# APPNP graph propagation with edge attention, layer normalisation and GELU output

A Trainium2 kernel in raw Bass, and a series of changes to it. Each change is traced through the code, then its result is given.

The kernel runs as a row of phases. In the phases printed, each engine has its own instruction stream, and semaphores order the streams; the `Chain` helper counts an engine's own instructions on one semaphore. `slots_phase` zeroes the edge lists in DRAM, packs one key per edge and stores the keys. `adjacency_phase` gathers key rows, builds one-hot tiles on the vector engine, multiplies them into four PSUM tiles, and lets the scalar engine evict them to `out8[b]` and row counts to `part[b]`, which are copied to `sums` to decide whether the dense path is allowed. `appnp_phase` runs ten propagation steps, either with dense matrices in `NB` buffers ordered by `loaded[b]` and `summed[b]` or with gathers, and chunks of edges pass through `stage[b]` from `fetch` to `fill` to `scatter`. Later phases read the scattered lists to form attention weights, window sums and the normalised output.

## The inputs

The reference program's inputs, by name, type and shape:

~~~text
x: float32 [6250, 128]
src: int32 [106250]
dst: int32 [106250]
edge_attr_128: float32 [106250, 128]
L1_gnn_W_att_w: float32 [256]
L1_gnn_W_att_b: float32 [1]
~~~

## The kernel

This version passes the check below. Parts that the changes do not touch are left out, as marked.

~~~python
import concourse.bass as bass
from concourse import mybir
from contextlib import ExitStack, contextmanager
P = 128
FINE = 8
KEY_ROWS = 3
SRC_BITS = 13
MOST_EQUAL = 15.0
STEPS = 10
ALPHA = 0.1
SLOPE = 0.2
EPS = 1e-5
BIG = 1e30
ONE, SCORE, DST1, SRC1, SRC = 128, 129, 130, 131, 132
ROW = 133
FP32, FP16, BF16 = mybir.dt.float32, mybir.dt.float16, mybir.dt.bfloat16
FP8, I32, U32, U16, U8 = mybir.dt.float8e4, mybir.dt.int32, mybir.dt.uint32, mybir.dt.uint16, mybir.dt.uint8
ALU = mybir.AluOpType
ACT = mybir.ActivationFunctionType
X = mybir.AxisListType.X
XY = mybir.AxisListType.XY
class Shapes:
# ... lines 23 to 38 left out
class Chain:
    def __init__(self, eng, sem):
        self.eng, self.sem, self.n = eng, sem, 0
    def add(self, ins):
        ins.then_inc(self.sem, 1)
        self.n = self.n + 1
    def wait(self):
        self.eng.wait_ge(self.sem, self.n)
    def link(self, ins):
        self.add(ins)
        self.wait()
    @contextmanager
    def loop(self, trips, per):
# ... lines 52 to 69 left out
def scratch(nc, name, shape, dtype):
    return nc.dram_tensor(name, shape, dtype)
# ... lines 72 to 84 left out
def slots_phase(nc, s, c, k, src, dst, att_w, att_b):
    ctx = ExitStack()
    with ctx:
        def sb(name, shape, dt):
            return ctx.enter_context(nc.sbuf_tensor(name, shape, dt))
        def sem(name):
            return ctx.enter_context(nc.semaphore(name))
        EP, ET, W = s.EP, s.ET, s.W
# ... lines 93 to 98 left out
        count = sb("count", [EP, ET], FP32)
        slot = [sb("slot_d", [EP, ET], FP32), sb("slot_s", [EP, ET], FP32)]
        own = sb("own_order", [EP, ET], FP32)
        tail = sb("tail_keys", [1, s.KR * P - s.edges], I32)
        key = sb("keys", [EP, ET], I32)
        total = [sb("tot_d", [P, W], FP32), sb("tot_s", [P, W], FP32)]
        accum = sb("accum", [P, 1], FP32)
# ... lines 106 to 128 left out
        ps_deg = ctx.enter_context(nc.psum_tensor("ps_deg", [P, 512], FP32))
        ps = [ctx.enter_context(nc.psum_tensor(f"ps_tot{i}", [P, 512], FP32)) for i in range(4)]
        loaded, consts, own_dve, hots, hist, summed, totals = (
            sem("sl_loaded"), sem("sl_consts"), sem("sl_dve"), sem("sl_hots"), sem("sl_hist"),
            sem("sl_summed"), sem("sl_totals"))
        stored, keyed, degs = sem("sl_stored"), sem("sl_keyed"), sem("sl_degs")
        memd = sem("sl_memd")
        zeros = sb("zeros", [P, s.CAP * ROW], FP32)
        blank, zeroed = sem("sl_blank"), sem("sl_zeroed")
        lists = [k["list"][n].rearrange("(w p q) f -> w p (q f)", p=P, q=s.CAP) for n in range(2)]
        block = ctx.enter_context(nc.Block())
        @block.scalar
        def _(eng):
            eng.wait_ge(blank, 1)
            with eng.Fori(0, W) as w:
                for n in range(2):
                    eng.dma_start(lists[n][bass.ds(w, 1), :, :].squeeze(0), zeros[:, :]).then_inc(zeroed, 16)
            eng.wait_ge(zeroed, 16 * 2 * W)
        @block.sync
        def _(eng):
            eng.wait_ge(memd, 1)
# ... lines 150 to 155 left out
            eng.dma_start(c["we"][:, :], w2[1:2, :].broadcast_to([P, P])).then_inc(loaded, 16)
            eng.dma_start(c["b"][:, :], att_b.rearrange("(a n) -> a n", a=1).broadcast_to([P, 1])).then_inc(loaded, 16)
            eng.wait_ge(keyed, 1)
            flat = k["keys"].rearrange("r c -> (r c)")
            eng.dma_start(flat[0:s.edges].rearrange("(p t) -> p t", t=ET), key[:, :]).then_inc(stored, 16)
            eng.dma_start(flat[s.edges:s.KR * P].rearrange("(a n) -> a n", a=1), tail[:, :]).then_inc(stored, 16)
            eng.wait_ge(stored, 32)
        @block.gpsimd
        def _(eng):
            def iota(out, pattern, base, mult):
# ... lines 166 to 180 left out
        N_CONSTS = 13
        @block.vector
        def _(eng):
            ch = Chain(eng, own_dve)
            eng.memset(ends[0][:, ET:ET + 1], 1 << SRC_BITS).then_inc(memd, 1)
            eng.memset(k["spare_row"][:, :], 0)
            eng.memset(zeros[:, :], 0.0).then_inc(blank, 1)
            ch.add(eng.memset(c["ones"][:, :], 1.0))
            ch.add(eng.memset(ones_e[:, :], 1.0))
            ch.add(eng.memset(k["flags"][:, :], 0.0))
# ... lines 191 to 217 left out
            ch.link(eng.tensor_scalar(key[:, :], ends[0][:, 0:ET], SRC_BITS, None, ALU.logical_shift_left))
            eng.tensor_tensor(key[:, :], key[:, :], ends[1][:, 0:ET], ALU.bitwise_or).then_inc(keyed, 1)
            ch.link(eng.tensor_tensor(count[:, :], ends[0][:, 0:ET], ends[0][:, 1:ET + 1], ALU.is_gt))
            ch.link(eng.tensor_reduce(most[0:EP, 0:1], count[:, :], X, ALU.add))
# ... lines 222 to 228 left out
            with ch.loop(n_ch, 0) as i:
                for b in range(2):
# ... lines 231 to 235 left out
                    eng.tensor_tensor(hot_hi[:, b, :, :], wrow16[0:EP, :].unsqueeze(1).broadcast_to([EP, s.CH, W]),
                                      window[0][cols].unsqueeze(2).broadcast_to([EP, s.CH, W]),
                                      ALU.is_equal).then_inc(hots, 1)
            eng.wait_ge(summed, 2)
            for n in range(2):
                ch.add(eng.tensor_tensor(first[n][:, :], ps[0][:, n * W:(n + 1) * W], winbase[:, :], ALU.add))
# ... lines 242 to 262 left out
            eng.tensor_copy(k["deg0"][:, :], ps_deg[:, 0:W]).then_inc(degs, 1)
            eng.wait_ge(summed, 3)
            ch.link(eng.tensor_tensor(at8[:, 0:W], ps[3][:, 0:W], wstart[:, 0:W], ALU.add))
            ch.link(eng.tensor_tensor(at8[:, :], at8[:, :], mask8[:, :], ALU.mult))
            ch.link(eng.tensor_reduce(start8[:, :], at8[:, :].rearrange("p (g w) -> p g w", w=8), X, ALU.add))
            ch.link(eng.tensor_copy(start8i[:, :], start8[:, :]))
            ch.link(eng.tensor_scalar(row8i[:, :], start8i[:, :], 7, None, ALU.logical_shift_right))
            ch.link(eng.tensor_copy(rowf[:, :], row8i[:, :]))
            for r in range(KEY_ROWS):
                ch.add(eng.tensor_scalar(k["keyrow"][:, r, :], rowf[:, :], float(r), None, ALU.add))
            ch.link(eng.tensor_copy(c8[:, :], ps[3][:, W:2 * W]))
            ch.link(eng.tensor_reduce(k["most8"][:, :], c8[:, :], X, ALU.max))
        @block.tensor
        def _(eng):
            eng.sem_inc(hist, 2)
            eng.wait_ge(totals, 1)
            for n in range(2):
                eng.matmul(ps[0][:, n * W:(n + 1) * W], c["before"][:, :], total[n][:, :], start=True, stop=True)
                eng.matmul(ps[1][:, n * W:(n + 1) * W], c["ones"][:, :], total[n][:, :], start=True, stop=True)
            eng.matmul(ps[2][:, 0:1], c["ones"][:, :], most[:, 0:1], start=True, stop=True).then_inc(summed, 2)
            n_ch = ET // (2 * s.CH)
            def chunk(b, n, first, last):
                eng.wait_ge(hots, 2 * n + 2)
                for t in range(s.CH):
                    m = eng.matmul(ps_deg[:, 0:W], hot_lo[:, b, t, :], hot_hi[:, b, t, :],
                                   start=first and t == 0, stop=last and t == s.CH - 1)
                m.then_inc(hist, 1)
# ... lines 290 to 299 left out
            eng.matmul(ps[3][:, 0:W], below[:, :], k["deg0"][:, :], start=True, stop=True)
            eng.matmul(ps[3][:, W:2 * W], group[:, :], k["deg0"][:, :], start=True, stop=True).then_inc(summed, 1)
def credit(eng, k, row, sem):
    eng.dma_start(k["spare"][row:row + 1, :], k["spare_row"][0:1, :]).then_inc(sem, 16)
def kept(nc, sb, s):
    k = {}
# ... lines 306 to 322 left out
    k["spare_row"] = sb("k_spare", [1, 16], I32)
    k["dense"] = sb("k_dense", [P, 1], I32)
    k["by_window"] = sb("k_by_window", [P, 1], I32)
    k["keys"] = scratch(nc, "edge_keys", [s.KR, P], I32).ap()
    return k
def of_edges(nc, sb, s, k):
    k["slot"] = [sb("k_slot_d", [s.EP, s.ET], I32), sb("k_slot_s", [s.EP, s.ET], I32)]
    k["end1"] = [sb("k_dst1", [s.EP, s.ET], FP32), sb("k_src1", [s.EP, s.ET], FP32)]
    k["src_i"] = sb("k_src_i", [s.EP, s.ET], I32)
def adjacency_phase(nc, s, c, k):
    ctx = ExitStack()
    with ctx:
        def sb(name, shape, dt):
            return ctx.enter_context(nc.sbuf_tensor(name, shape, dt))
        def sem(name):
            return ctx.enter_context(nc.semaphore(name))
        W, FG, FC, R = s.W, s.FG, s.FC, KEY_ROWS
        RING = 4
        G = P // FINE
        NK = FG * R * P
# ... lines 343 to 359 left out
        psum = [ctx.enter_context(nc.psum_tensor(f"a_ps{i}", [P, 512], FP32)) for i in range(RING)]
        pst = [ctx.enter_context(nc.psum_tensor(f"a_pst{i}", [P, 512], FP32)) for i in range(2)]
# ... lines 362 to 369 left out
        def windows(eng, body):
            if W > 1:
                with eng.Fori(0, W // 2) as i:
                    for b in range(2):
                        body(2 * i + b, b, i)
            if W % 2:
                body(W - 1, 0, W // 2)
        @block.gpsimd
        def _(eng):
            eng.iota(cols[:, :], [[1, FC]], base=0, channel_multiplier=0,
                     allow_small_or_imprecise_dtypes=True).then_inc(consts, 1)
            eng.iota(row16[:, :], [[1, P]], base=0, channel_multiplier=0,
                     allow_small_or_imprecise_dtypes=True).then_inc(consts, 1)
            for g in range(FG):
                for r in range(R):
                    eng.indirect_dma_start(
                        key[:, g, r, :], None, k["keys"],
                        bass.IndirectOffsetOnAxis(ap=k["keyrow"][:, r, g:g + 1], axis=0)).then_inc(gathered, 16)
            eng.wait_ge(most_ready, 1)
            eng.partition_all_reduce(allmost[:, :], most[:, :], P, bass.bass_isa.ReduceOp.max).then_inc(most_all, 1)
        @block.vector
        def _(eng):
# ... lines 392 to 397 left out
            ch.link(eng.tensor_scalar(flat(tmp), flat(key), P - 1, None, ALU.bitwise_and))
            eng.tensor_copy(flat(lowf), flat(tmp)).then_inc(ready, 1)
            ch.link(eng.tensor_scalar(flat(key), flat(key), 7, None, ALU.logical_shift_right))
            eng.wait_ge(ready, 1)
            ch.add(eng.tensor_copy(flat(column), flat(key)))
            for g in range(FG):
                ch.add(eng.tensor_scalar(node[:, g, :, :], node[:, g, :, :], k["base8"][:, g:g + 1], None,
                                         ALU.subtract))
            ch.wait()
            ch.add(eng.tensor_scalar(flat(inside), flat(node), 0.0, None, ALU.is_ge))
            ch.link(eng.scalar_tensor_tensor(flat(column), flat(column), float(FINE), flat(node), ALU.mult, ALU.add))
            ch.link(eng.scalar_tensor_tensor(flat(inside), flat(node), float(FINE - 1), flat(inside),
                                             ALU.is_le, ALU.mult))
            ch.link(eng.tensor_scalar(flat(inside), flat(inside), -1024.0, 1024.0, ALU.mult, ALU.add))
            eng.tensor_tensor(flat(column), flat(column), flat(inside), ALU.add).then_inc(ready, 1)
            eng.wait_ge(consts, 2)
            eng.wait_ge(copied, 2 + len(turns))
            def body(j, b, visit):
                for g in range(G):
                    n = j * G + g
                    r0 = g % RING
                    eng.wait_ge(built, n + 1)
                    for r in range(R):
                        eng.tensor_scalar(hot_low[:, r0, r, :], row16[:, :], turned[0][:, r, bass.ds(n, 1)], None,
                                          ALU.is_equal)
                        ins = eng.tensor_scalar(hot_col[:, r0, r, :], cols[:, :], turned[1][:, r, bass.ds(n, 1)],
                                                None, ALU.is_equal)
                    ins.then_inc(hot, 1)
            windows(eng, body)
            eng.wait_ge(summed, W)
            ch.add(eng.tensor_reduce(most[:, 0:1], sums[:, :], X, ALU.max))
            eng.tensor_copy(most[:, 1:2], k["most8"][:, :]).then_inc(most_ready, 1)
            eng.wait_ge(most_all, 1)
            ch.link(eng.tensor_scalar(most[:, 2:3], allmost[:, 0:1], MOST_EQUAL, None, ALU.is_le))
            ch.link(eng.tensor_scalar(most[:, 3:4], allmost[:, 1:2], float((R - 1) * P), None, ALU.is_le))
            ch.link(eng.tensor_tensor(most[:, 2:3], most[:, 2:3], most[:, 3:4], ALU.mult))
            ch.link(eng.tensor_tensor(most[:, 2:3], most[:, 2:3], k["flags"][:, 2:3], ALU.mult))
            ch.link(eng.tensor_copy(k["dense"][:, :], most[:, 2:3]))
# ... lines 436 to 443 left out
            def body(j, b, visit):
                for g in range(G):
                    n = j * G + g
                    eng.wait_ge(hot, n + 1)
                    eng.wait_ge(evicted, n + 1)
                    for r in range(R):
                        m = eng.matmul(psum[g % RING][:, 0:FC], hot_low[:, g % RING, r, :], hot_col[:, g % RING, r, :],
                                       start=r == 0, stop=r == R - 1)
                    m.then_inc(built, 1)
            windows(eng, body)
        @block.scalar
        def _(eng):
            eng.sem_inc(copied, 2)
            for i, (g, r, n) in enumerate(turns):
                eng.wait_ge(turn, i + 1)
                eng.copy(turned[n][:, r, g * P:(g + 1) * P], pst[i % 2][:, 0:P]).then_inc(copied, 1)
            eng.sem_inc(evicted, RING)
            def body(j, b, visit):
                eng.wait_ge(stored[b], 16 * visit)
                eng.wait_ge(summed, j)
                for g in range(G):
                    n = j * G + g
                    eng.wait_ge(built, RING + n + 1)
                    eng.sem_inc(begun, 1)
                    eng.activation(out8[b][:, :, FINE * g:FINE * (g + 1)],
                                   psum[g % RING][:, 0:FC].rearrange("p (w f) -> p w f", f=FINE), ACT.Copy,
                                   accum_out=part[b][:, g:g + 1], saturate=False).then_inc(evicted, 1)
                eng.wait_ge(evicted, RING + (j + 1) * G)
                eng.copy(sums[:, bass.ds(j * G, G)], part[b][:, :]).then_inc(summed, 1)
            windows(eng, body)
        @block.sync
        def _(eng):
            def body(j, b, visit):
                eng.wait_ge(evicted, RING + (j + 1) * G)
                eng.dma_start(k["adj"][bass.ds(j, 1), :, :].squeeze(0),
                              out8[b][:, :, :].rearrange("p w n -> p (w n)").bitcast(U32)).then_inc(stored[b], 16)
            windows(eng, body)
            for b in range(2):
                eng.wait_ge(stored[b], 16 * ((W + 1 - b) // 2))
def load_nodes(eng, s, tile, x, done):
    full, rest = s.nodes // P, s.nodes % P
    eng.dma_start(tile[:, 0:full, :], x[0:full * P, :].rearrange("(w p) f -> p w f", p=P)).then_inc(done, 16)
    if rest:
        eng.dma_start(tile[0:rest, full, :], x[full * P:s.nodes, :]).then_inc(done, 16)
    return 32 if rest else 16
def prepare_phase(nc, s, c, k, v, x):
    ctx = ExitStack()
    with ctx:
        def sb(name, shape, dt):
            return ctx.enter_context(nc.sbuf_tensor(name, shape, dt))
        def sem(name):
            return ctx.enter_context(nc.semaphore(name))
        W = s.W
# ... lines 497 to 507 left out
        def _(eng):
            eng.wait_ge(blank, 1)
            counts[0] = load_nodes(eng, s, z, x, loaded)
        @block.scalar
        def _(eng):
            eng.activation(k["root"][:, :], k["deg"][:, :], ACT.Sqrt).then_inc(rooted, 1)
        @block.gpsimd
        def _(eng):
            eng.wait_ge(part, 1)
            eng.partition_all_reduce(power[:, :], most[:, :], P, bass.bass_isa.ReduceOp.max).then_inc(whole, 1)
        @block.vector
        def _(eng):
            ch = Chain(eng, own_dve)
            eng.memset(z[:, W - 1, :], 0.0).then_inc(blank, 1)
            ch.link(eng.reciprocal(k["keep"][:, :], k["deg"][:, :]))
            ch.add(eng.tensor_scalar(k["keep"][:, :], k["keep"][:, :], 1.0 - ALPHA, None, ALU.mult))
# ... lines 524 to 526 left out
            ch.link(eng.tensor_tensor(z[:, :, :], z[:, :, :], wide(inv_root), ALU.mult))
            eng.tensor_reduce(most[:, :], z[:, :, :], XY, ALU.max, apply_absolute_value=True).then_inc(part, 1)
            eng.wait_ge(whole, 1)
            bits, sbits = power[:, :].bitcast(I32), scale[:, :].bitcast(I32)
# ... lines 531 to 539 left out
def appnp_phase(nc, s, c, k, v, edge_rows):
    ctx = ExitStack()
    with ctx:
        def sb(name, shape, dt):
            return ctx.enter_context(nc.sbuf_tensor(name, shape, dt))
        def sem(name):
            return ctx.enter_context(nc.semaphore(name))
        W, CAP = s.W, s.CAP
        NB = max([b for b in range(3, 8) if W % b == 0] or [4])
# ... lines 549 to 552 left out
        psum = [ctx.enter_context(nc.psum_tensor(f"z_ps{b}", [P, 512], FP32)) for b in range(NB)]
# ... lines 554 to 562 left out
        psg = ctx.enter_context(nc.psum_tensor("g_ps", [P, 512], FP32))
        EP, rounds = s.EP, W // NB
        ES = s.ET // STEPS
        CHUNKS = rounds // 2 * 2 + 1
# ... lines 567 to 575 left out
        begun_p, freed = sem("sc_begun_p"), sem("sc_freed")
        most_ready, most_all, stage_dve, filled, begun, ones_set = (
            sem("sc_most"), sem("sc_most_all"), sem("sc_dve"), sem("sc_filled"), sem("sc_begun"), sem("sc_ones"))
        fetched = [sem(f"sc_fetched{b}") for b in range(2)]
        scattered = sem("sc_scattered")
        edges = edge_rows.rearrange("(p t) f -> p t f", t=s.ET)
        g_saved, g_meta, g_rows, g_hot, g_sum, g_used, g_done, g_own, g_begun = (
            sem("ge_saved"), sem("ge_meta"), sem("ge_rows"), sem("ge_hot"), sem("ge_sum"), sem("ge_used"),
            sem("ge_done"), sem("ge_own"), sem("ge_begun"))
        block = ctx.enter_context(nc.Block())
        def is_dense(eng):
            return eng.value_load(k["dense"][0:1, 0:1], min_val=0, max_val=1) == 1
        def which_chunk(pair, par, half, u):
            step, i, n = pair * 2 + par, half * 2 + u, par * CHUNKS + u
            return step * CHUNKS + i, step * ES + i * stride, n % 2, pair * CHUNKS + half + n // 2
        def steps(eng, body, chunk=None):
            with eng.Fori(0, STEPS // 2) as pair:
                for par in range(2):
                    step = pair * 2 + par
                    def one_chunk(half, u, size):
                        if chunk:
                            chunk(*which_chunk(pair, par, half, u), size)
                    def nb_windows(i):
                        for b in range(NB):
                            body(step, par, i * NB + b, b, step * visits[b] + i)
                    if rounds > 1:
                        with eng.Fori(0, rounds // 2) as half:
                            for u in range(2):
                                one_chunk(half, u, stride)
                                nb_windows(half * 2 + u)
                    one_chunk(CHUNKS // 2, 0, last)
                    if rounds % 2:
                        nb_windows(rounds - 1)
                    for b in range(W % NB):
                        body(step, par, W - W % NB + b, b, step * visits[b] + rounds)
        def edge_chunks(eng, chunk):
            with eng.Fori(0, STEPS // 2) as pair:
                for par in range(2):
                    if CHUNKS > 1:
                        with eng.Fori(0, CHUNKS // 2) as half:
                            for u in range(2):
                                chunk(*which_chunk(pair, par, half, u), stride)
                    chunk(*which_chunk(pair, par, CHUNKS // 2, 0), last)
        def fetch(eng, n, first, b, visit, size):
            eng.wait_ge(freed, n + 1)
            eng.dma_start(stage[b][:, 0:size, 0:P], edges[:, bass.ds(first, size), :]).then_inc(fetched[b], 16)
        def fill(eng, n, first, b, visit, size):
            cols = slice(None), bass.ds(first, size)
            now = stage[b][:, 0:size, :]
            ch = Chain(eng, stage_dve)
            ch.n = n * 3 + 1
            ch.wait()
            eng.wait_ge(freed, n + 1)
            eng.sem_inc(begun, 1)
            for side in range(2):
                eng.tensor_copy(place[b][:, side, 0:size], k["slot"][side][cols])
                eng.tensor_copy(now[:, :, DST1 + side], k["end1"][side][cols])
            eng.tensor_copy(now[:, :, SRC].bitcast(I32), k["src_i"][cols])
            eng.wait_ge(fetched[b], 16 * (visit + 1))
            ch.link(eng.tensor_tensor(product[:, 0:size, :], now[:, :, 0:P],
                                      c["we"][0:EP, :].unsqueeze(1).broadcast_to([EP, size, P]), ALU.mult))
            eng.tensor_reduce(now[:, :, SCORE], product[:, 0:size, :], X, ALU.add).then_inc(filled, 1)
            eng.wait_ge(filled, n + 1)
            ch.link(eng.tensor_reduce(chunk_most[:, :], now[:, :, SCORE], X, ALU.max, apply_absolute_value=True))
            ch.add(eng.tensor_tensor(most[0:EP, :], most[0:EP, :], chunk_most[:, :], ALU.max))
        def scatter(eng, n, first, b, visit, size):
            eng.wait_ge(filled, n + 1)
            eng.sem_inc(begun_p, 1)
            for e in range(size):
                for side in range(2):
                    eng.indirect_dma_start(
                        k["list"][side], bass.IndirectOffsetOnAxis(ap=place[b][:, side, e:e + 1], axis=0),
                        stage[b][:, e, :], None).then_inc(scattered, 16)
            eng.wait_ge(scattered, 2 * 16 * (first + size))
            eng.sem_inc(freed, 1)
        def chunks(eng, body, step_start=lambda step: None):
            with eng.Fori(0, STEPS) as step:
                step_start(step)
# ... lines 654 to 657 left out
        def _(eng):
            with eng.If(is_dense(eng)):
                def body(step, par, j, b, visit):
                    eng.wait_ge(summed[b], visit + 1)
                    eng.dma_start(matrix[b][:, :, :].rearrange("p w n -> p (w n)").bitcast(U32),
                                  k["adj"][bass.ds(j, 1), :, :].squeeze(0)).then_inc(loaded[b], 16)
                steps(eng, body, lambda *chunk: fetch(eng, *chunk))
            with eng.Else():
                edge_chunks(eng, lambda *chunk: fetch(eng, *chunk))
                eng.wait_ge(freed, 2 + STEPS * CHUNKS)
                listed = k["list"][0].rearrange("(w p q) f -> w p q f", p=P, q=CAP)
                def step_start(step):
                    eng.wait_ge(g_done, step * W + 1)
                    eng.dma_start(k["z_rows"].rearrange("(w p) f -> p w f", p=P), z[:, :, :]).then_inc(g_saved, 16)
                def body(step, ck, q):
                    eng.wait_ge(g_saved, 16 * (step + 1))
                    eng.wait_ge(g_used, q + 1)
                    eng.dma_start(meta[:, :, :], listed[bass.ds(ck, 1), :, :, DST1:SRC + 1].squeeze(0))\
                       .then_inc(g_meta, 16)
                chunks(eng, body, step_start)
        @block.gpsimd
        def _(eng):
            eng.sem_inc(freed, 2)
            edge_chunks(eng, lambda *chunk: scatter(eng, *chunk))
            with eng.If(is_dense(eng)):
                eng.drain()
            with eng.Else():
                def body(step, ck, q):
                    eng.wait_ge(g_meta, 16 * (q + 1))
                    eng.sem_inc(g_begun, 1)
                    for t in range(CAP):
                        eng.indirect_dma_start(gathered[:, t, :], None, k["z_rows"], bass.IndirectOffsetOnAxis(
                            ap=meta[:, t, 2:3].bitcast(I32), axis=0)).then_inc(g_rows, 16)
                chunks(eng, body)
                eng.wait_ge(g_rows, 16 * CAP * STEPS * W * W)
            eng.wait_ge(most_ready, 1)
            eng.partition_all_reduce(all_most[:, :], most[:, :], P, bass.bass_isa.ReduceOp.max).then_inc(most_all, 1)
        @block.tensor
        def _(eng):
# ... lines 697 to 700 left out
            with eng.If(is_dense(eng)):
                def body(step, par, j, b, visit):
                    eng.wait_ge(updated, step * W + 1)
                    eng.wait_ge(loaded[b], 16 * (visit + 1))
                    eng.wait_ge(added[b], visit + 1)
                    out = psum[b][:, 0:2 * P]
                    eng.matmul(out, c["ident16"][:, :], pieces[par][:, bass.ds(j, 1), :].squeeze(1),
                               start=True, stop=False)
                    for w in range(W):
                        m = eng.matmul(out, matrix[b][:, w, :], pieces[par][:, w, :], start=False, stop=w == W - 1)
                    m.then_inc(summed[b], 1)
                steps(eng, body)
            with eng.Else():
                def body(step, ck, q):
                    eng.wait_ge(g_hot, q + 1)
                    eng.wait_ge(g_rows, 16 * CAP * (q + 1))
                    for t in range(CAP):
                        m = eng.matmul(psg[:, 0:P], hot[:, t, :], gathered[:, t, :], start=t == 0, stop=t == CAP - 1)
                    m.then_inc(g_sum, 1)
                chunks(eng, body)
        @block.scalar
        def _(eng):
            with eng.If(is_dense(eng)):
                def body(step, par, j, b, visit):
                    eng.wait_ge(summed[b], visit + 2)
                    eng.wait_ge(added[b], visit + 1)
                    eng.activation(part[b][:, :], psum[b][:, P:2 * P], ACT.Copy,
                                   scale=k["keep"][:, bass.ds(j, 1)]).then_inc(scaled, 1)
                steps(eng, body)
            with eng.Else():
                eng.drain()
        @block.vector
        def _(eng):
            eng.memset(most[:, :], 0.0).then_inc(stage_dve, 1)
            for b in range(2):
                eng.memset(stage[b][:, :, ONE:ONE + 1], 1.0)
            eng.sem_inc(own_dve, 1)
            with eng.If(is_dense(eng)):
                def body(step, par, j, b, visit):
                    n = step * W + j
                    now = z[:, bass.ds(j, 1), :].squeeze(1)
                    new = pieces[1 - par][:, bass.ds(j, 1), :].squeeze(1)
                    eng.wait_ge(scaled, n + 1)
                    eng.scalar_tensor_tensor(now, psum[b][:, 0:P], k["keep"][:, bass.ds(j, 1)], part[b][:, :],
                                             ALU.mult, ALU.add).then_inc(added[b], 1)
                    eng.wait_ge(added[b], visit + 2)
                    eng.tensor_tensor(now, now, z01[:, bass.ds(j, 1), :].squeeze(1), ALU.add).then_inc(own_dve, 1)
                    eng.wait_ge(own_dve, 2 * n + 2)
                    eng.tensor_copy(new[:, 0:P], now).then_inc(own_dve, 1)
                    eng.wait_ge(own_dve, 2 * n + 3)
                    eng.tensor_tensor(new[:, P:2 * P], now, new[:, 0:P], ALU.subtract).then_inc(updated, 1)
                steps(eng, body, lambda *chunk: fill(eng, *chunk))
            with eng.Else():
# ... lines 754 to 757 left out
                with eng.Fori(0, STEPS) as step:
                    eng.wait_ge(g_saved, 16 * (step + 1))
                    eng.wait_ge(g_own, step * per + 1)
                    eng.tensor_copy(names[:, :], c["row1"][:, :]).then_inc(g_own, 1)
                    with eng.Fori(0, W) as w:
                        own = step * per + 2 + 4 * w
                        eng.wait_ge(g_own, own)
                        eng.wait_ge(g_done, step * W + w + 1)
                        eng.memset(acc[:, :], 0.0).then_inc(g_own, 1)
                        with eng.Fori(0, W) as ck:
# ... lines 768 to 773 left out
                            eng.wait_ge(g_sum, q + 1)
                            eng.wait_ge(g_used, q + 1)
                            eng.tensor_tensor(acc[:, :], acc[:, :], psg[:, 0:P], ALU.add).then_inc(g_used, 1)
                        now = z[:, bass.ds(w, 1), :].squeeze(1)
                        eng.wait_ge(g_used, (step * W + w + 1) * W + 1)
                        eng.tensor_tensor(acc[:, :], acc[:, :], now, ALU.add).then_inc(g_own, 1)
                        eng.wait_ge(g_own, own + 2)
                        eng.tensor_scalar(acc[:, :], acc[:, :], k["keep"][:, bass.ds(w, 1)], None,
                                          ALU.mult).then_inc(g_own, 1)
                        eng.tensor_scalar(names[:, :], names[:, :], float(P), None, ALU.add).then_inc(g_own, 1)
                        eng.wait_ge(g_own, own + 4)
                        eng.tensor_tensor(now, acc[:, :], z01[:, bass.ds(w, 1), :].squeeze(1),
                                          ALU.add).then_inc(g_done, 1)
                    eng.wait_ge(g_done, (step + 1) * W + 1)
            eng.drain().then_inc(most_ready, 1)
            eng.wait_ge(most_all, 1)
# ... lines 790 to 803 left out
def maxima_phase(nc, s, c, k):
    ctx = ExitStack()
    with ctx:
        def sb(name, shape, dt):
            return ctx.enter_context(nc.sbuf_tensor(name, shape, dt))
        def sem(name):
            return ctx.enter_context(nc.semaphore(name))
        W, CAP = s.W, s.CAP
# ... lines 812 to 819 left out
        psum = [ctx.enter_context(nc.psum_tensor(f"m_ps{i}", [P, 512], FP32)) for i in range(banks)]
        pst = ctx.enter_context(nc.psum_tensor("m_pst", [P, 512], FP32))
# ... lines 822 to 827 left out
        PER = 5
        block = ctx.enter_context(nc.Block())
        @block.sync
        def _(eng):
            def body(w, ck, q, b, visit):
                eng.wait_ge(turns[b], 2 * visit)
                for n in range(2):
                    eng.dma_start(meta[b][:, n, :, :], listed[n][bass.ds(ck, 1), :, :, SCORE:SRC].squeeze(0))\
                       .then_inc(loaded[b], 16)
            window_chunks(eng, s, k, body)
            eng.wait_ge(flat, 1)
            eng.dma_start(k["node_rows"][:, 1, :], turned[0:W, :]).then_inc(stored, 16)
            eng.wait_ge(stored, 16)
        @block.vector
        def _(eng):
            ch = Chain(eng, own_dve)
            ch.link(eng.memset(best[:, :], -BIG))
            def body(w, ck, q, b, visit):
# ... lines 846 to 857 left out
                for n in range(2):
                    eng.wait_ge(turns[b], 2 * visit + n + 1)
                    for g in range(banks):
                        t = min(4, CAP - 4 * g)
                        eng.tensor_reduce(cand[:, n * banks + g:n * banks + g + 1], psum[g][:, 0:t * P], X,
                                          ALU.max).then_inc(reads, 1)
                eng.wait_ge(reads, banks + 2 * banks * (q + 1))
                ch.link(eng.tensor_reduce(new_best[:, :], cand[:, :], X, ALU.max))
# ... lines 866 to 869 left out
            eng.wait_ge(turn, 1)
            eng.tensor_copy(turned[0:W, :], pst[0:W, 0:P]).then_inc(flat, 1)
        @block.tensor
        def _(eng):
            eng.sem_inc(reads, banks)
            def body(w, ck, q, b, visit):
                for n in range(2):
                    eng.wait_ge(masks, 2 * q + n + 1)
                    for t in range(CAP):
                        if t % 4 == 0:
                            eng.wait_ge(reads, (2 * q + n) * banks + t // 4 + 1)
                        m = eng.transpose(psum[t // 4][:, (t % 4) * P:(t % 4 + 1) * P], masked[b][:, n, t, :],
                                          c["ident"][:, :])
                    m.then_inc(turns[b], 1)
            window_chunks(eng, s, k, body)
            eng.wait_ge(final, 1)
            eng.transpose(pst[0:W, 0:P], best[:, :], c["ident"][:, :]).then_inc(turn, 1)
# ... lines 887 to 897 left out
def nodes_phase(nc, s, c, k, v, x):
    ctx = ExitStack()
    with ctx:
        def sb(name, shape, dt):
            return ctx.enter_context(nc.sbuf_tensor(name, shape, dt))
        def sem(name):
            return ctx.enter_context(nc.semaphore(name))
        W = s.W
# ... lines 906 to 908 left out
        pst = ctx.enter_context(nc.psum_tensor("n_pst", [P, 512], FP32))
# ... lines 910 to 916 left out
        def _(eng):
            counts[0] = load_nodes(eng, s, other, x, loaded)
            eng.wait_ge(flat, 1)
            eng.dma_start(k["node_rows"][:, 0, :], turned[0:W, :]).then_inc(stored, 16)
            eng.wait_ge(stored, 16)
        @block.scalar
        def _(eng):
            eng.wait_ge(varied, 1)
            eng.activation(var[:, :], var[:, :], ACT.Sqrt).then_inc(rooted, 1)
        @block.tensor
        def _(eng):
            eng.wait_ge(scored, 1)
            eng.transpose(pst[0:W, 0:P], score[:, :], c["ident"][:, :]).then_inc(turn, 1)
        @block.vector
        def _(eng):
            ch = Chain(eng, own_dve)
            ch.link(eng.tensor_tensor(z[:, :, :], z[:, :, :], wide(k["root"]), ALU.mult))
            ch.link(eng.tensor_scalar(z[:, :, :], z[:, :, :], k["unscale"][:, 0:1], 0.0, ALU.mult, ALU.max))
            eng.wait_ge(loaded, counts[0])
            ch.link(eng.tensor_tensor(z[:, :, :], z[:, :, :], other[:, :, :], ALU.add))
            layer_norm(eng, ch, s, z, other, mean, var, rooted, varied)
            ch.link(eng.tensor_tensor(other[:, :, :], z[:, :, :],
                                      c["wn"][:, :].unsqueeze(1).broadcast_to([P, W, P]), ALU.mult))
            ch.link(eng.tensor_reduce(score[:, :], other[:, :, :], X, ALU.add))
            eng.tensor_scalar(score[:, :], score[:, :], c["b"][:, 0:1], None, ALU.add).then_inc(scored, 1)
            eng.wait_ge(turn, 1)
            eng.tensor_copy(turned[0:W, :], pst[0:W, 0:P]).then_inc(flat, 1)
def attention_phase(nc, s, c, k, v):
    ctx = ExitStack()
    with ctx:
        def sb(name, shape, dt):
            return ctx.enter_context(nc.sbuf_tensor(name, shape, dt))
        def sem(name):
            return ctx.enter_context(nc.semaphore(name))
        W, CAP = s.W, s.CAP
        T = 2 * CAP
# ... lines 953 to 964 left out
        psum = [ctx.enter_context(nc.psum_tensor(f"t_ps{b}", [P, 512], FP32)) for b in range(2)]
# ... lines 966 to 971 left out
        PER = 6
        block = ctx.enter_context(nc.Block())
        @block.sync
        def _(eng):
            def body(w, ck, q, b, visit):
                eng.wait_ge(summed[b], visit)
                for n in range(2):
                    eng.dma_start(rows[b][:, n, :, :].rearrange("p q f -> p (q f)"),
                                  listed[n][bass.ds(ck, 1), :, :].squeeze(0)).then_inc(loaded[b], 16)
                eng.dma_start(tables[b][:, :, :],
                              k["node_rows"][bass.ds(w, 1), :, :].broadcast_to([P, 2, P])).then_inc(loaded[b], 16)
            window_chunks(eng, s, k, body)
# ... lines 984 to 1014 left out
        def _(eng):
            def body(w, ck, q, b, visit):
                eng.wait_ge(scored, q + 1)
                eng.activation(weight[b][:, :, :], score[b][:, :, :], ACT.Exp).then_inc(weighed, 1)
                eng.wait_ge(summed[b], visit + 1)
                eng.copy(sums[b][:, :], psum[b][:, 0:P + 1]).then_inc(read, 1)
            window_chunks(eng, s, k, body)
# ... lines 1022 to 1046 left out
        def _(eng):
            def body(w, ck, q, b, visit):
                for t in range(T):
                    n, i = t // CAP, t % CAP
                    eng.wait_ge(hot, T * q + t + 1)
                    m = eng.matmul(psum[b][:, 0:P + 1], weights[:, n, i, :], rows[b][:, n, i, 0:P + 1],
                                   start=t == 0, stop=t == T - 1)
                m.then_inc(summed[b], 1)
            window_chunks(eng, s, k, body)
# ... lines 1056 to 1066 left out
def windows_phase(nc, s, c, k, v):
    ctx = ExitStack()
    with ctx:
        def sb(name, shape, dt):
            return ctx.enter_context(nc.sbuf_tensor(name, shape, dt))
        def sem(name):
            return ctx.enter_context(nc.semaphore(name))
        W, CAP = s.W, s.CAP
        sums, totals = v["z01"], v["total"]
        GROUPS = [(n, t, min(t + 4, CAP)) for n in range(2) for t in range(0, CAP, 4)]
        NG = len(GROUPS)
# ... lines 1078 to 1094 left out
        ps_hot = [ctx.enter_context(nc.psum_tensor(f"w_ps_hot{i}", [P, 512], FP32)) for i in range(2)]
        ps_max = [ctx.enter_context(nc.psum_tensor(f"w_ps_max{i}", [P, 512], FP32)) for i in range(3)]
        ps_pair = ctx.enter_context(nc.psum_tensor("w_ps_pair", [P, 512], FP32))
        ps_sum = ctx.enter_context(nc.psum_tensor("w_ps_sum", [P, 512], FP32))
# ... lines 1099 to 1105 left out
        FREE = 6
# ... lines 1107 to 1111 left out
        def _(eng):
            with eng.If(by_window(eng)):
                def body(w, b, visit):
                    eng.wait_ge(halves, 2 * w + 2)
                    for n in range(2):
                        eng.dma_start(rows[b][:, n, :, :].rearrange("p q f -> p (q f)"),
                                      listed[n][bass.ds(w, 1), :, :].squeeze(0)).then_inc(loaded[b], 16)
                by_three(eng, 0, W, body)
            with eng.Else():
                eng.drain()
        @block.vector
        def _(eng):
            with eng.If(by_window(eng)):
# ... lines 1125 to 1127 left out
                HOT, PAIR, MAX = 2, 2, 8
                PER = HOT + PAIR + MAX
# ... lines 1130 to 1181 left out
                def body(w, b, visit):
                    ch.n = counted + w * PER
                    one_hot(*after(w, b, visit))
                    weigh(w, b, visit)
                    maxima(*after(w, b, visit))
# ... lines 1187 to 1219 left out
                def body(w, b, visit):
                    exponent(w)
                    spread(*after(w, b, visit))
                    take_sums(w - 1)
# ... lines 1224 to 1230 left out
        def _(eng):
            with eng.If(by_window(eng)):
                def body(w, b, visit):
                    eng.wait_ge(hots, 2 * w + 2)
                    eng.wait_ge(max_turns, NG * w + 1)
                    eng.sem_inc(begun, 1)
                    eng.tensor_tensor(scores[:, 1, :, :], hot[b][:, 1, :, :],
                                      lifted[b][:, 1, :].unsqueeze(2).broadcast_to([P, CAP, P]),
                                      ALU.mult).then_inc(scored_p, 1)
                by_three(eng, 0, W, body)
            with eng.Else():
                eng.drain()
# ... lines 1243 to 1288 left out
                def body(w, b, visit):
                    turn(*after(w, b, visit))
                    look_up(*after(w, b, visit))
                    sum_up(w, b, visit)
# ... lines 1293 to 1296 left out
def output_phase(nc, s, c, k, v, out):
    ctx = ExitStack()
    with ctx:
        def sb(name, shape, dt):
            return ctx.enter_context(nc.sbuf_tensor(name, shape, dt))
        def sem(name):
            return ctx.enter_context(nc.semaphore(name))
        W = s.W
# ... lines 1305 to 1328 left out
        def _(eng):
            eng.wait_ge(ready, 1)
            eng.activation(t[:, :, :], t[:, :, :], ACT.Gelu).then_inc(gelu, 1)
            eng.wait_ge(varied, 1)
            eng.activation(var[:, :], var[:, :], ACT.Sqrt).then_inc(rooted, 1)
        @block.sync
        def _(eng):
            eng.wait_ge(normed, 1)
            full, rest = s.nodes // P, s.nodes % P
            eng.dma_start(out[0:full * P, :].rearrange("(w p) f -> p w f", p=P), t[:, 0:full, :]).then_inc(stored, 16)
            if rest:
                eng.dma_start(out[full * P:s.nodes, :], t[0:rest, full, :]).then_inc(stored, 16)
            eng.wait_ge(stored, 32 if rest else 16)
def gnn_kernel(nc, x, src, dst, edge_rows, att_w, att_b, out):
    s = Shapes(x.shape[0], src.shape[0])
    ctx = ExitStack()
    with ctx:
        def sb(name, shape, dt):
            return ctx.enter_context(nc.sbuf_tensor(name, shape, dt))
# ... lines 1348 to 1350 left out
        with ExitStack() as steps:
            def sb_steps(name, shape, dt):
                return steps.enter_context(nc.sbuf_tensor(name, shape, dt))
# ... lines 1354 to 1364 left out
_INS = ["x", "src", "dst", "edge_attr_128", "L1_gnn_W_att_w", "L1_gnn_W_att_b"]
def kernel(**inputs):
# ... lines 1367 to 1372 left out
    for name in _INS:
        a = _np.ascontiguousarray(inputs[name])
        arrays[f"in_{name}_dram"] = a
        args.append(nc.dram_tensor(f"in_{name}_dram", a.shape, _mybir.dt.from_np(a.dtype), kind="ExternalInput").ap())
    shape = inputs["x"].shape
    args.append(nc.dram_tensor("out_dram", shape, _mybir.dt.float32, kind="ExternalOutput").ap())
# ... lines 1379 to 1382 left out
~~~

## The check

Each version is built for the chip and then run in the instruction-level simulator with its race detector on. The run must end, and the outputs must be finite and agree with the reference within bounds. A version can fail by a data race (a PSUM bank conflict among them), a semaphore race, a deadlock, NaN or inf, wrong values, a read of memory that it has not written, or a refusal by the build. The simulator fills memory that was never written with NaN and refuses most reads of bytes that still belong to an earlier tile.

## Change 1, to the kernel above

~~~diff
--- before.py
+++ after.py
@@ -3,7 +3,9 @@
 from contextlib import ExitStack, contextmanager
 P = 128
 FINE = 8
-KEY_ROWS = 3
+KEY_ROWS = 2
+SHIFT_BITS = 5
+SHIFTS = P >> SHIFT_BITS
 SRC_BITS = 13
 MOST_EQUAL = 15.0
 STEPS = 10
@@ -99,7 +101,7 @@
         count = sb("count", [EP, ET], FP32)
         slot = [sb("slot_d", [EP, ET], FP32), sb("slot_s", [EP, ET], FP32)]
         own = sb("own_order", [EP, ET], FP32)
-        tail = sb("tail_keys", [1, s.KR * P - s.edges], I32)
+        tail = sb("tail_keys", [1, s.KR * P - s.edges + P], I32)
         key = sb("keys", [EP, ET], I32)
         total = [sb("tot_d", [P, W], FP32), sb("tot_s", [P, W], FP32)]
         accum = sb("accum", [P, 1], FP32)
@@ -156,10 +158,16 @@
             eng.dma_start(c["we"][:, :], w2[1:2, :].broadcast_to([P, P])).then_inc(loaded, 16)
             eng.dma_start(c["b"][:, :], att_b.rearrange("(a n) -> a n", a=1).broadcast_to([P, 1])).then_inc(loaded, 16)
             eng.wait_ge(keyed, 1)
-            flat = k["keys"].rearrange("r c -> (r c)")
-            eng.dma_start(flat[0:s.edges].rearrange("(p t) -> p t", t=ET), key[:, :]).then_inc(stored, 16)
-            eng.dma_start(flat[s.edges:s.KR * P].rearrange("(a n) -> a n", a=1), tail[:, :]).then_inc(stored, 16)
-            eng.wait_ge(stored, 32)
+            for i in range(SHIFTS):
+                skip = i << SHIFT_BITS
+                flat = k["keys"][i * s.KR:(i + 1) * s.KR, :].rearrange("r c -> (r c)")
+                begin = flat[0:ET - skip].rearrange("(a n) -> a n", a=1)
+                middle = flat[ET - skip:s.edges - skip].rearrange("(p t) -> p t", t=ET)
+                end = flat[s.edges - skip:s.KR * P].rearrange("(a n) -> a n", a=1)
+                eng.dma_start(begin, key[0:1, skip:ET]).then_inc(stored, 16)
+                eng.dma_start(middle, key[1:EP, :]).then_inc(stored, 16)
+                eng.dma_start(end, tail[:, 0:end.shape[1]]).then_inc(stored, 16)
+            eng.wait_ge(stored, 16 * 3 * SHIFTS)
         @block.gpsimd
         def _(eng):
             def iota(out, pattern, base, mult):
@@ -266,8 +274,12 @@
             ch.link(eng.tensor_tensor(at8[:, :], at8[:, :], mask8[:, :], ALU.mult))
             ch.link(eng.tensor_reduce(start8[:, :], at8[:, :].rearrange("p (g w) -> p g w", w=8), X, ALU.add))
             ch.link(eng.tensor_copy(start8i[:, :], start8[:, :]))
-            ch.link(eng.tensor_scalar(row8i[:, :], start8i[:, :], 7, None, ALU.logical_shift_right))
-            ch.link(eng.tensor_copy(rowf[:, :], row8i[:, :]))
+            ch.add(eng.tensor_scalar(row8i[:, :], start8i[:, :], 7, None, ALU.logical_shift_right))
+            ch.link(eng.tensor_scalar(start8i[:, :], start8i[:, :], SHIFT_BITS, None, ALU.logical_shift_right))
+            ch.link(eng.tensor_scalar(start8i[:, :], start8i[:, :], SHIFTS - 1, None, ALU.bitwise_and))
+            ch.add(eng.tensor_copy(rowf[:, :], row8i[:, :]))
+            ch.link(eng.tensor_copy(start8[:, :], start8i[:, :]))
+            ch.link(eng.scalar_tensor_tensor(rowf[:, :], start8[:, :], float(s.KR), rowf[:, :], ALU.mult, ALU.add))
             for r in range(KEY_ROWS):
                 ch.add(eng.tensor_scalar(k["keyrow"][:, r, :], rowf[:, :], float(r), None, ALU.add))
             ch.link(eng.tensor_copy(c8[:, :], ps[3][:, W:2 * W]))
@@ -323,7 +335,7 @@
     k["spare_row"] = sb("k_spare", [1, 16], I32)
     k["dense"] = sb("k_dense", [P, 1], I32)
     k["by_window"] = sb("k_by_window", [P, 1], I32)
-    k["keys"] = scratch(nc, "edge_keys", [s.KR, P], I32).ap()
+    k["keys"] = scratch(nc, "edge_keys", [SHIFTS * s.KR, P], I32).ap()
     return k
 def of_edges(nc, sb, s, k):
     k["slot"] = [sb("k_slot_d", [s.EP, s.ET], I32), sb("k_slot_s", [s.EP, s.ET], I32)]
@@ -429,7 +441,7 @@
             eng.tensor_copy(most[:, 1:2], k["most8"][:, :]).then_inc(most_ready, 1)
             eng.wait_ge(most_all, 1)
             ch.link(eng.tensor_scalar(most[:, 2:3], allmost[:, 0:1], MOST_EQUAL, None, ALU.is_le))
-            ch.link(eng.tensor_scalar(most[:, 3:4], allmost[:, 1:2], float((R - 1) * P), None, ALU.is_le))
+            ch.link(eng.tensor_scalar(most[:, 3:4], allmost[:, 1:2], float(R * P - P // SHIFTS), None, ALU.is_le))
             ch.link(eng.tensor_tensor(most[:, 2:3], most[:, 2:3], most[:, 3:4], ALU.mult))
             ch.link(eng.tensor_tensor(most[:, 2:3], most[:, 2:3], k["flags"][:, 2:3], ALU.mult))
             ch.link(eng.tensor_copy(k["dense"][:, :], most[:, 2:3]))
@@ -454,13 +466,14 @@
         @block.scalar
         def _(eng):
             eng.sem_inc(copied, 2)
+            eng.sem_inc(summed, 1)
             for i, (g, r, n) in enumerate(turns):
                 eng.wait_ge(turn, i + 1)
                 eng.copy(turned[n][:, r, g * P:(g + 1) * P], pst[i % 2][:, 0:P]).then_inc(copied, 1)
             eng.sem_inc(evicted, RING)
             def body(j, b, visit):
-                eng.wait_ge(stored[b], 16 * visit)
-                eng.wait_ge(summed, j)
+                eng.wait_ge(stored[b], 16 * visit + 16)
+                eng.wait_ge(summed, j + 1)
                 for g in range(G):
                     n = j * G + g
                     eng.wait_ge(built, RING + n + 1)
@@ -477,9 +490,11 @@
                 eng.wait_ge(evicted, RING + (j + 1) * G)
                 eng.dma_start(k["adj"][bass.ds(j, 1), :, :].squeeze(0),
                               out8[b][:, :, :].rearrange("p w n -> p (w n)").bitcast(U32)).then_inc(stored[b], 16)
+            for b in range(2):
+                credit(eng, k, b, stored[b])
             windows(eng, body)
             for b in range(2):
-                eng.wait_ge(stored[b], 16 * ((W + 1 - b) // 2))
+                eng.wait_ge(stored[b], 16 * ((W + 1 - b) // 2) + 16)
 def load_nodes(eng, s, tile, x, done):
     full, rest = s.nodes // P, s.nodes % P
     eng.dma_start(tile[:, 0:full, :], x[0:full * P, :].rearrange("(w p) f -> p w f", p=P)).then_inc(done, 16)
~~~

The change gathers two rows of keys instead of three, from four shifted copies in `k["keys"]`, and starts `summed` and `stored[b]` at one credit each in `adjacency_phase`. Two things are to be checked: whether the vector engine's `eng.wait_ge(summed, W)` is met only after the last copy into `sums`, and whether the two rows named by `k["keyrow"]` hold every key of their group.

The scalar block now runs `eng.sem_inc(summed, 1)` before its windows, and each window adds one more through `eng.copy(sums[:, bass.ds(j * G, G)], part[b][:, :]).then_inc(summed, 1)`. Its own wait was raised to match: for j = W - 1, `eng.wait_ge(summed, j + 1)` asks for W, which is the credit and the W - 1 earlier copies.

The vector engine still has `eng.wait_ge(summed, W)`. That is the very count at which the scalar engine only enters its last window. The last copy stands further on, behind `eng.wait_ge(evicted, RING + (j + 1) * G)`, and it supplies the last G = 16 columns of `sums`. So `eng.tensor_reduce(most[:, 0:1], sums[:, :], X, ALU.max)` is free to read all columns while those 16 are unwritten.

The key rows hold. Copy i starts 32 * i keys in, so a group's start lies at offset 0 to 31 of its first row. The bound is 256 - 32 = 224 keys, and 31 + 224 = 255 fits in two rows. The read of `sums` is the failure.

Verdict: it reads memory that it has not written, or goes out of bounds.

Result: the version read memory that it had not written, or went out of bounds.

~~~text
RuntimeError: Attempt to read data for sbuf tensor a_sums (id: 99) accessed memory that's partially uninitialized
~~~

## Change 2, to the kernel above

~~~diff
--- before.py
+++ after.py
@@ -624,7 +624,6 @@
             now = stage[b][:, 0:size, :]
             ch = Chain(eng, stage_dve)
             ch.n = n * 3 + 1
-            ch.wait()
             eng.wait_ge(freed, n + 1)
             eng.sem_inc(begun, 1)
             for side in range(2):
~~~

The change removes the `ch.wait()` on `stage_dve` at the head of `fill`, leaving the later waits of the chunk as they are. Two things are to be checked: whether the first `ch.link` of a chunk returns only after the previous chunk's update of `most` from `chunk_most`, and whether the copies into `place[b]` and `stage[b]` are ordered by `freed` after their last readers.

`stage_dve` gets one increment from `eng.memset(most[:, :], 0.0)` and three per chunk: the product, the reduce into `chunk_most`, and the update of `most`. Before chunk n the total is 3n + 1, which is what `ch.n = n * 3 + 1` sets. The first `ch.link` raises `ch.n` to 3n + 2 and waits for it. No more than 3n + 2 increments have been issued by then, so every one must have landed, the previous chunk's update of `most` among them. Only after that do this chunk's reduce overwrite `chunk_most` and its update read `most`. `product` is rewritten by that link's own instruction, before its wait, but its previous reader was waited for by `eng.wait_ge(filled, n + 1)` in the previous chunk.

The copies ahead of the link write `place[b]` and `stage[b]`. `freed` starts at 2 and rises by one after each chunk's `scattered` wait, so `freed` at n + 1 means chunks 0 to n - 2 are scattered. `CHUNKS` is odd, so b alternates across steps and chunk n - 2 was the last user of this b. Its vector reduce of `SCORE` was already awaited by a `ch.link`.

Verdict: it passes the check.

Result: the version passed the check.

## Change 3, to the kernel above

~~~diff
--- before.py
+++ after.py
@@ -658,20 +658,18 @@
         def _(eng):
             with eng.If(is_dense(eng)):
                 def body(step, par, j, b, visit):
-                    eng.wait_ge(summed[b], visit + 1)
+                    eng.wait_ge(summed[b], visit)
                     eng.dma_start(matrix[b][:, :, :].rearrange("p w n -> p (w n)").bitcast(U32),
                                   k["adj"][bass.ds(j, 1), :, :].squeeze(0)).then_inc(loaded[b], 16)
-                steps(eng, body, lambda *chunk: fetch(eng, *chunk))
+                steps(eng, body)
             with eng.Else():
-                edge_chunks(eng, lambda *chunk: fetch(eng, *chunk))
-                eng.wait_ge(freed, 2 + STEPS * CHUNKS)
                 listed = k["list"][0].rearrange("(w p q) f -> w p q f", p=P, q=CAP)
                 def step_start(step):
-                    eng.wait_ge(g_done, step * W + 1)
+                    eng.wait_ge(g_done, step * W)
                     eng.dma_start(k["z_rows"].rearrange("(w p) f -> p w f", p=P), z[:, :, :]).then_inc(g_saved, 16)
                 def body(step, ck, q):
                     eng.wait_ge(g_saved, 16 * (step + 1))
-                    eng.wait_ge(g_used, q + 1)
+                    eng.wait_ge(g_used, q)
                     eng.dma_start(meta[:, :, :], listed[bass.ds(ck, 1), :, :, DST1:SRC + 1].squeeze(0))\
                        .then_inc(g_meta, 16)
                 chunks(eng, body, step_start)
~~~

The change drops the `fetch` calls from the sync engine in `appnp_phase` and lowers its waits on `summed[b]`, `g_done` and `g_used` by one. Two things are to be checked: whether `fetched[b]` reaches every count that `fill` waits for, and whether the lowered waits still hold each DMA until the earlier accesses to `matrix[b]`, `z` and `meta` are finished.

`fetch` carries `.then_inc(fetched[b], 16)`, and the diff removes both of its calls. `steps(eng, body)` leaves `chunk` as None, so `one_chunk` issues nothing. `fill` of chunk 0 waits for `fetched[0]` at 16, a count `fetch` no longer supplies. That would park the vector queue, but the sync queue runs on.

In the dense branch the tensor engine adds one to `summed[b]` per visit, while the scalar engine asks for `visit + 2` before it reads that visit's product. The count therefore carries one credit. The old wait, `visit + 1`, meant that the product of visit - 1 had finished with `matrix[b]`. The new wait allows one product fewer.

For b = 0, visit 0 waits for 0 and visit 1 waits for 1, which the credit alone meets. Sync never waits on `loaded[b]`, so two DMAs into `matrix[0]` can be in flight together. The Trainium skill's page "DMA: Bandwidth & Descriptors" says that sharing a queue does not order their writes. This race needs nothing from the parked engine, so it comes before the stall. In the other branch `g_done` and `g_used` lose one step the same way.

Verdict: it fails with a data race.

Result: the version failed with a data race.

~~~text
RaceCondition: Single-core race (core 0)
WRITE(matrix0) without proper synchronization with prior op WRITE(matrix0) that updates ap_loaded0 to 16, but this WRITE only waited on ap_loaded0 >= 0. Both are SDMA packets (numbered per (queue, engine) ring, over the whole run, in the order their producers registered them): prior is packets on HWDGE queue of SP (qSPDynamicHW) engines 0,1,2,3,4,5,6,7,8,9,10,11,12,13,14,15 (#59 on engine 0); current is packets on HWDGE queue of SP (qSPDynamicHW) engines 0,1,2,3,4,5,6,7,8,9,10,11,12,13,14,15 (#66 on engine 0): same ring (engine 0), but no packet from #59 up to (not including) #66 carries DMB o [cut]
[cut]
~~~

## Change 4, to the kernel above

~~~diff
--- before.py
+++ after.py
@@ -3,7 +3,9 @@
 from contextlib import ExitStack, contextmanager
 P = 128
 FINE = 8
-KEY_ROWS = 3
+KEY_ROWS = 2
+SHIFT_BITS = 5
+SHIFTS = P >> SHIFT_BITS
 SRC_BITS = 13
 MOST_EQUAL = 15.0
 STEPS = 10
@@ -99,7 +101,7 @@
         count = sb("count", [EP, ET], FP32)
         slot = [sb("slot_d", [EP, ET], FP32), sb("slot_s", [EP, ET], FP32)]
         own = sb("own_order", [EP, ET], FP32)
-        tail = sb("tail_keys", [1, s.KR * P - s.edges], I32)
+        tail = sb("tail_keys", [1, s.KR * P - s.edges + P], I32)
         key = sb("keys", [EP, ET], I32)
         total = [sb("tot_d", [P, W], FP32), sb("tot_s", [P, W], FP32)]
         accum = sb("accum", [P, 1], FP32)
@@ -156,10 +158,16 @@
             eng.dma_start(c["we"][:, :], w2[1:2, :].broadcast_to([P, P])).then_inc(loaded, 16)
             eng.dma_start(c["b"][:, :], att_b.rearrange("(a n) -> a n", a=1).broadcast_to([P, 1])).then_inc(loaded, 16)
             eng.wait_ge(keyed, 1)
-            flat = k["keys"].rearrange("r c -> (r c)")
-            eng.dma_start(flat[0:s.edges].rearrange("(p t) -> p t", t=ET), key[:, :]).then_inc(stored, 16)
-            eng.dma_start(flat[s.edges:s.KR * P].rearrange("(a n) -> a n", a=1), tail[:, :]).then_inc(stored, 16)
-            eng.wait_ge(stored, 32)
+            for i in range(SHIFTS):
+                skip = i << SHIFT_BITS
+                flat = k["keys"][i * s.KR:(i + 1) * s.KR, :].rearrange("r c -> (r c)")
+                begin = flat[0:ET - skip].rearrange("(a n) -> a n", a=1)
+                middle = flat[ET - skip:s.edges - skip].rearrange("(p t) -> p t", t=ET)
+                end = flat[s.edges - skip:s.KR * P].rearrange("(a n) -> a n", a=1)
+                eng.dma_start(begin, key[0:1, skip:ET]).then_inc(stored, 16)
+                eng.dma_start(middle, key[1:EP, :]).then_inc(stored, 16)
+                eng.dma_start(end, tail[:, 0:end.shape[1]]).then_inc(stored, 16)
+            eng.wait_ge(stored, 16 * 3 * SHIFTS)
         @block.gpsimd
         def _(eng):
             def iota(out, pattern, base, mult):
@@ -266,8 +274,12 @@
             ch.link(eng.tensor_tensor(at8[:, :], at8[:, :], mask8[:, :], ALU.mult))
             ch.link(eng.tensor_reduce(start8[:, :], at8[:, :].rearrange("p (g w) -> p g w", w=8), X, ALU.add))
             ch.link(eng.tensor_copy(start8i[:, :], start8[:, :]))
-            ch.link(eng.tensor_scalar(row8i[:, :], start8i[:, :], 7, None, ALU.logical_shift_right))
-            ch.link(eng.tensor_copy(rowf[:, :], row8i[:, :]))
+            ch.add(eng.tensor_scalar(row8i[:, :], start8i[:, :], 7, None, ALU.logical_shift_right))
+            ch.link(eng.tensor_scalar(start8i[:, :], start8i[:, :], SHIFT_BITS, None, ALU.logical_shift_right))
+            ch.link(eng.tensor_scalar(start8i[:, :], start8i[:, :], SHIFTS - 1, None, ALU.bitwise_and))
+            ch.add(eng.tensor_copy(rowf[:, :], row8i[:, :]))
+            ch.link(eng.tensor_copy(start8[:, :], start8i[:, :]))
+            ch.link(eng.scalar_tensor_tensor(rowf[:, :], start8[:, :], float(s.KR), rowf[:, :], ALU.mult, ALU.add))
             for r in range(KEY_ROWS):
                 ch.add(eng.tensor_scalar(k["keyrow"][:, r, :], rowf[:, :], float(r), None, ALU.add))
             ch.link(eng.tensor_copy(c8[:, :], ps[3][:, W:2 * W]))
@@ -323,7 +335,7 @@
     k["spare_row"] = sb("k_spare", [1, 16], I32)
     k["dense"] = sb("k_dense", [P, 1], I32)
     k["by_window"] = sb("k_by_window", [P, 1], I32)
-    k["keys"] = scratch(nc, "edge_keys", [s.KR, P], I32).ap()
+    k["keys"] = scratch(nc, "edge_keys", [SHIFTS * s.KR, P], I32).ap()
     return k
 def of_edges(nc, sb, s, k):
     k["slot"] = [sb("k_slot_d", [s.EP, s.ET], I32), sb("k_slot_s", [s.EP, s.ET], I32)]
@@ -424,12 +436,12 @@
                                                 None, ALU.is_equal)
                     ins.then_inc(hot, 1)
             windows(eng, body)
-            eng.wait_ge(summed, W)
+            eng.wait_ge(summed, W + 1)
             ch.add(eng.tensor_reduce(most[:, 0:1], sums[:, :], X, ALU.max))
             eng.tensor_copy(most[:, 1:2], k["most8"][:, :]).then_inc(most_ready, 1)
             eng.wait_ge(most_all, 1)
             ch.link(eng.tensor_scalar(most[:, 2:3], allmost[:, 0:1], MOST_EQUAL, None, ALU.is_le))
-            ch.link(eng.tensor_scalar(most[:, 3:4], allmost[:, 1:2], float((R - 1) * P), None, ALU.is_le))
+            ch.link(eng.tensor_scalar(most[:, 3:4], allmost[:, 1:2], float(R * P - P // SHIFTS), None, ALU.is_le))
             ch.link(eng.tensor_tensor(most[:, 2:3], most[:, 2:3], most[:, 3:4], ALU.mult))
             ch.link(eng.tensor_tensor(most[:, 2:3], most[:, 2:3], k["flags"][:, 2:3], ALU.mult))
             ch.link(eng.tensor_copy(k["dense"][:, :], most[:, 2:3]))
@@ -454,13 +466,14 @@
         @block.scalar
         def _(eng):
             eng.sem_inc(copied, 2)
+            eng.sem_inc(summed, 1)
             for i, (g, r, n) in enumerate(turns):
                 eng.wait_ge(turn, i + 1)
                 eng.copy(turned[n][:, r, g * P:(g + 1) * P], pst[i % 2][:, 0:P]).then_inc(copied, 1)
             eng.sem_inc(evicted, RING)
             def body(j, b, visit):
-                eng.wait_ge(stored[b], 16 * visit)
-                eng.wait_ge(summed, j)
+                eng.wait_ge(stored[b], 16 * visit + 16)
+                eng.wait_ge(summed, j + 1)
                 for g in range(G):
                     n = j * G + g
                     eng.wait_ge(built, RING + n + 1)
@@ -477,9 +490,11 @@
                 eng.wait_ge(evicted, RING + (j + 1) * G)
                 eng.dma_start(k["adj"][bass.ds(j, 1), :, :].squeeze(0),
                               out8[b][:, :, :].rearrange("p w n -> p (w n)").bitcast(U32)).then_inc(stored[b], 16)
+            for b in range(2):
+                credit(eng, k, b, stored[b])
             windows(eng, body)
             for b in range(2):
-                eng.wait_ge(stored[b], 16 * ((W + 1 - b) // 2))
+                eng.wait_ge(stored[b], 16 * ((W + 1 - b) // 2) + 16)
 def load_nodes(eng, s, tile, x, done):
     full, rest = s.nodes // P, s.nodes % P
     eng.dma_start(tile[:, 0:full, :], x[0:full * P, :].rearrange("(w p) f -> p w f", p=P)).then_inc(done, 16)
~~~

The change gathers two key rows from four shifted copies in `k["keys"]` instead of three from one, and offsets the counts of `summed` and `stored[b]` by one credit. Two things are to be checked: whether every wait on `summed` and `stored[b]` allows for its credit, and whether the copy chosen in `rowf` puts all keys of a group accepted by the `most8` bound into two rows.

`summed` gets one from `eng.sem_inc(summed, 1)` and one per copied window. The scalar engine enters window j at j + 1, the credit and j copies, and the vector engine waits for `W + 1`, the credit and all W copies, before it reduces `sums`. `stored[b]` gets 16 from `credit` and 16 per store. Window j waits for `16 * visit + 16`, the credit and every earlier store of `out8[b]`. A store is issued only after its window's evictions, which follow that wait, so no two DMAs on one `stored[b]` overlap. The closing wait, `16 * ((W + 1 - b) // 2) + 16`, counts all visits and the credit.

`SHIFTS` is 128 >> 5 = 4, and copy i begins at key 32 * i. A start of 128 * r + 32 * i + o, with o below 32, lies in copy i at row r, offset o. `rowf` is i * KR + r, built from bits 5 and 6 of the start and from its shift by 7. The bound accepts 256 - 32 = 224 keys, so the last is at 31 + 223 = 254, inside two rows. The three stores per copy are contiguous, and `end` exceeds `s.KR * P - s.edges` by at most 96, within the added P. All 12 DMAs are awaited at 192.

Verdict: it passes the check.

Result: the version passed the check.

## Change 5, on top of change 4

~~~diff
--- before.py
+++ after.py
@@ -472,8 +472,8 @@
                 eng.copy(turned[n][:, r, g * P:(g + 1) * P], pst[i % 2][:, 0:P]).then_inc(copied, 1)
             eng.sem_inc(evicted, RING)
             def body(j, b, visit):
-                eng.wait_ge(stored[b], 16 * visit + 16)
-                eng.wait_ge(summed, j + 1)
+                eng.wait_ge(stored[b], 16 * visit)
+                eng.wait_ge(summed, j)
                 for g in range(G):
                     n = j * G + g
                     eng.wait_ge(built, RING + n + 1)
@@ -490,11 +490,9 @@
                 eng.wait_ge(evicted, RING + (j + 1) * G)
                 eng.dma_start(k["adj"][bass.ds(j, 1), :, :].squeeze(0),
                               out8[b][:, :, :].rearrange("p w n -> p (w n)").bitcast(U32)).then_inc(stored[b], 16)
-            for b in range(2):
-                credit(eng, k, b, stored[b])
             windows(eng, body)
             for b in range(2):
-                eng.wait_ge(stored[b], 16 * ((W + 1 - b) // 2) + 16)
+                eng.wait_ge(stored[b], 16 * ((W + 1 - b) // 2))
 def load_nodes(eng, s, tile, x, done):
     full, rest = s.nodes // P, s.nodes % P
     eng.dma_start(tile[:, 0:full, :], x[0:full * P, :].rearrange("(w p) f -> p w f", p=P)).then_inc(done, 16)
~~~

The change removes the `credit` DMAs on `stored[b]` and lowers the scalar engine's waits on `stored[b]` and `summed` by one step, keeping the initial increment of `summed`. Two things are to be checked: whether `summed` at `j` means that the earlier contents of `part[b]` have been copied to `sums`, and whether `stored[b]` at `16 * visit` means that `out8[b]` has been stored.

The scalar engine issues `eng.sem_inc(summed, 1)` first and then one counted copy per window. At `eng.wait_ge(summed, j)` the count holds the credit and j - 1 copies. The Trainium skill's page "PSUM — Partial Sum Buffer" calls the ScalarE queue a strict FIFO, so these are the copies of windows 0 to j - 2. `windows` gives window j the buffer b = j % 2, including an odd last window, which gets b = 0. The earlier contents of `part[b]` belong to window j - 2, and they are in `sums` before `accum_out` writes again. The copy that may be outstanding, of window j - 1, reads the other buffer. The vector engine waits for `W + 1`, the credit and all W copies, so the reduce sees all of `sums`.

With the credits gone, `stored[b]` counts stores alone. Window j = 2 * i + b has visit i, and i stores of `out8[b]` went before it, so `16 * visit` needs all of them whole. The next store on that b is issued only after this window's evictions, so it cannot add to the count early. The closing wait, `16 * ((W + 1 - b) // 2)`, is the number of visits of each b times 16.

Verdict: it passes the check.

Result: the version passed the check.
